# A change to a kernel

A Trainium2 kernel in raw Bass. Each change is traced through the code before it is run; then its result is given, and at the end why.

## The inputs

From the reference program:

~~~python
kernel_name = 'mk_decoder_preln_d2_seqx_r8_2d64e8'
~~~

The reference program's inputs, by name, type and shape:

~~~text
x: float32 [32, 64, 128]
ctx_512: float32 [32, 64, 64]
itok_BxS2xS_0_7: int32 [32, 64, 64]
L0_attn_wq: float32 [128, 128]
L0_attn_bq: float32 [128]
L0_attn_wk: float32 [128, 128]
L0_attn_bk: float32 [128]
L0_attn_wv: float32 [128, 128]
L0_attn_bv: float32 [128]
L0_attn_wo: float32 [128, 128]
L0_attn_bo: float32 [128]
L0_xattn_Wq: float32 [128, 1024]
L0_xattn_Wk: float32 [64, 1024]
L0_xattn_Wv: float32 [64, 1024]
L0_xattn_Wo: float32 [1024, 128]
L0_xattn_bo: float32 [128]
L0_ffn_W1: float32 [128, 32]
L0_ffn_b1: float32 [32]
L0_ffn_W2: float32 [32, 8]
L0_ffn_b2: float32 [8]
L0_ffn_Wa: float32 [8, 128, 512]
L0_ffn_Wb: float32 [8, 512, 128]
L1_attn_Wq: float32 [128, 128]
L1_attn_Wk: float32 [128, 128]
L1_attn_Wv: float32 [128, 128]
L1_attn_Wo: float32 [128, 128]
L1_attn_norm_w: float32 [16]
L1_xattn_proj_in: float32 [8, 256, 128]
L1_xattn_proj_out: float32 [8, 128, 256]
L1_ffn_Wr: float32 [128, 16]
L1_ffn_br: float32 [16]
L1_ffn_W1: float32 [16, 128, 512]
L1_ffn_W3: float32 [16, 128, 512]
L1_ffn_W2: float32 [16, 512, 128]
L1_ffn_gamma: float32 [16, 128]
L1_ffn_beta: float32 [16, 128]
~~~

## The kernel

This version passes the check below. Parts that the changes do not touch are left out, as marked.

~~~python
from contextlib import ExitStack
import numpy as np
import concourse.bass as bass
from concourse import mybir
from concourse.alu_op_type import AluOpType as ALU
ACT = mybir.ActivationFunctionType
AX = mybir.AxisListType
F32 = mybir.dt.float32
I32 = mybir.dt.int32
U32 = mybir.dt.uint32
F32R = mybir.dt.float32r
B, S, D = 32, 64, 128
P = 128
T = B * S // P
EPS = 1e-5
H0, DH0 = 16, 8
HX, DX = 16, 64
CD = 64
JX = HX * CD // P
E0, F0, K0, R0 = 8, 512, 3, 32
H1, D1 = 8, 16
EX, FX = 8, 256
E1, F1, K1 = 16, 512, 2
SLOTS = (K1 * B * S + E1 * (P - 1)) // P
CAP = T * P
SPARE_ROW = E1 * CAP
IDLE = K1 * B * S
CONST_WIDTHS = [P, P + H0, H1, P, P, E1, SLOTS, E1, K1 * T, 1]
G = 4
# ... lines 30 to 35 stand in the diff
ZHALVES = 2 * ZSLOTS
C0, CX, C1 = F0 // P, FX // P, F1 // P
ZONE_LAG, ENS_LAG = 5, 9
ZONE_PART, ENS_PART = E0 * F0 // T, EX * FX // T
class Tally:
    def __init__(self, sem, unit=1):
        self.sem, self.unit, self.n = sem, unit, 0
    def on(self, instruction):
        instruction.then_inc(self.sem, self.unit)
        self.n += self.unit
        return self.n
class NormSemaphores:
    def __init__(self, sem, name):
        self.moments, self.root, self.normed = sem(f"{name}_moments"), sem(f"{name}_root"), sem(f"{name}_normed")
        self.turned, self.moved = sem(f"{name}_turned"), sem(f"{name}_moved")
class Norm:
    def __init__(self, sems, base, buffers, turn, h_of, hT_of, rounds=False):
        self.h, self.stat, self.mv, self.ve, self.rstd = buffers
        self.turn, self.h_of, self.hT_of, self.rounds = turn, h_of, hT_of, rounds
        self.moments, self.root = sems.moments, sems.root
        self.normed, self.turned, self.moved, self.base = sems.normed, sems.turned, sems.moved, base
def build(nc, a, out):
    a = dict(a)
    a["routed_rows"] = nc.dram_tensor("routed_rows", (SPARE_ROW + P, D + 1), F32, kind="Internal").ap()
    a["answers"] = nc.dram_tensor("answers", (IDLE + SLOTS * P, D), F32, kind="Internal").ap()
    ctx = ExitStack()
    with ctx:
        def sem(name):
            return ctx.enter_context(nc.semaphore(name))
        def sb(name, shape, dt=F32, at=None):
            return (at or ctx).enter_context(nc.sbuf_tensor(name, shape, dt))
        def twice(name, shape, dt=F32, at=None):
            return [sb(f"{name}{u}", shape, dt, at) for u in range(2)]
        def row(src, parts=P):
            return src.rearrange("(o n) -> o n", o=1).to_broadcast([parts, src.shape[0]])
        PE, DVE, ACTE, POOL, SP = nc.tensor, nc.vector, nc.scalar, nc.gpsimd, nc.sync
        banks = ctx.enter_context(nc.psum_tensor("banks", [P, 8, 512], F32))
        bank = [banks[:, k, :] for k in range(8)]
        X = sb("X", [P, T, D])
# ... lines 75 to 77 left out
        cut = iter(np.cumsum([0] + CONST_WIDTHS).tolist())
        ident, same_head0, head_of1, causal, before, ids, slot_start, first_rows, places_of, idle_place = (
            consts[:, c:c + w] for c, w in zip(cut, CONST_WIDTHS))
# ... lines 81 to 91 left out
        wpi, wpo = sb("wpi", [P, EX, FX]), sb("wpo", [P, EX, CX, D])
# ... lines 93 to 96 left out
        picked, gate = sb("picked", [P, G, S]), sb("gate", [P, T, EX])
# ... lines 98 to 127 left out
        zslot_row, zslot_zone = sb("zslot_row", [1, ZHALVES], U32, at=w3), sb("zslot_zone", [1, ZSLOTS], U32, at=w3)
        zslot_w = sb("zslot_w", [P, ZSLOTS], at=w3)
        zx = twice("zx", [P, 2, P], at=w3)
        zhid, zhidT = twice("zhid", [P, F0], at=w3), twice("zhidT", [P, C0, P], at=w3)
        zy, YT = twice("zy", [P, D], at=w3), sb("YT", [P, B * S], at=w3)
        w3.close()
        wz.close()
        w13 = sb("w13", [P, 2, E1 * F1])
        wpi_high, wpi_low = sb("wpi_high", [P, EX, FX]), sb("wpi_low", [P, EX, FX])
        rows = twice("rows", [P, G, K1, D + 1])
        lg, both = sb("lg", [P, G, E1]), sb("both", [P, G, E1])
        hots = [sb(f"hot{k}", [P, G, E1]) for k in range(K1)]
        earlier = sb("earlier", [P, G + 1, E1])
        rk = sb("rk", [P, K1, G])
        best8, best8_at, best8_f = sb("best8", [P, T, 8]), sb("best8_at", [P, G, 8], U32), sb("best8_f", [P, K1, G])
        row_at = sb("row_at", [P, K1, G], U32)
        place = sb("place", [P, G, E1])
        shares = sb("shares", [P, K1, T])
        next_row = sb("next_row", [P, E1])
        ones = sb("ones", [P, P])
        stat4, mv4, ve4, rstd4 = sb("stat4", [P, G, 6]), sb("mv4", [P, G, 2]), sb("ve4", [P, G]), sb("rstd4", [P, G])
        taken8, taken_step = sb("taken8", [1, E1 + 1]), sb("taken_step", [1, E1])
        hT4 = chosen[:].rearrange("p t s -> p (t s)")[:, 0:G * P].bitcast(F32).rearrange("p (t n) -> p t n", t=G)
        size, end, gap, size_i = sb("size", [1, E1]), sb("end", [1, E1]), sb("gap", [1, E1]), sb("size_i", [1, E1], I32)
        slot_ef = sb("slot_ef", [1, SLOTS])
        slot_e, slot_g, slot_row = (sb(n, [1, SLOTS], U32) for n in ("slot_e", "slot_g", "slot_row"))
        w4 = ExitStack()
        kT, qT = twice("kT", [P, P], at=w4), twice("qT", [P, P], at=w4)
        v1 = [sb(f"v1_{u}", [P, H1, 2 * D1], at=w4) for u in range(3)]
        in_hid = [t[:].rearrange("p c n -> p (c n)") for t in ghid]
        q4 = [t[:, 8 * P:12 * P].rearrange("p (s i) -> p s i", s=4) for t in in_hid]
        sm = [t[:, 12 * P:16 * P].rearrange("p (h i) -> p h i", h=H1) for t in in_hid]
        in_weight = weight[:].rearrange("p t k -> p (t k)")
        in_chosen = chosen[:].rearrange("p t k -> p (t k)").bitcast(F32)
# ... lines 162 to 167 stand in the diff
        eps_col = o_tok[0][:, S + 16:S + 17]
        w4.close()
        w6 = ExitStack()
        xg, yn = twice("xg", [P, D + 1], at=w6), [sb(f"yn{u}", [P, D], at=w6) for u in range(ANSWERS)]
        places, answer_at = sb("places", [P, SLOTS], at=w6), [sb(f"answer_at{u}", [P, 1], U32, at=w6) for u in range(ANSWERS)]
        aside, gb = twice("aside", [P, 1], at=w6), twice("gb", [P, 2 * D], at=w6)
        w6.close()
        silu = [t[:, 0, :] for t in ghid]
        prodT = [t[:, 1, :].rearrange("p (c n) -> p c n", n=P) for t in ghid]
        got = w13[:].rearrange("p k f -> p (k f)")[:, 0:T * K1 * D].rearrange("p (t k d) -> p t k d", k=K1, d=D)
        pe_end, dve_end, act_end, pool_end = sem("pe_end"), sem("dve_end"), sem("act_end"), sem("pool_end")
        first_ld, cx_ld, r_ld = Tally(sem("first_loaded"), 16), Tally(sem("cross_weights_loaded"), 16), Tally(sem("router_loaded"), 16)
        a_ld, t_ld = Tally(sem("causal_weights_loaded"), 16), Tally(sem("router1_loaded"), 16)
        zones_ld, ens_ld = Tally(sem("zone_weights_loaded"), 16), Tally(sem("ensemble_weights_loaded"), 16)
        experts_ld, narrow_ld = Tally(sem("expert_weights_loaded"), 16), Tally(sem("expert_second_weights_loaded"), 16)
        g_ld = Tally(sem("gates_loaded"), 16)
        out_st, padded = Tally(sem("stored"), 16), Tally(sem("rows_padded"), 16)
        filled = Tally(sem("filled"))
        folded, fold_moved_v, fold_moved_a = sem("folded"), sem("fold_moved_by_vector"), sem("fold_moved_by_scalar")
        stream_norms, store_norms = NormSemaphores(sem, "stream_norm"), NormSemaphores(sem, "store_norm")
        n0 = Norm(stream_norms, 0, norm_sets[0], bank[0][:, 0:P], lambda n: norm_sets[0][0][n % 2][:], lambda n: hT[n % 2][:])
        n0_added = sem("n0_added")
        q_made, kv_made, parts_made, biased = (sem(n) for n in ("q_made", "kv_made", "map_parts_made", "kv_biased"))
        mapped, sums_made, sums_masked, applied, divided0 = (sem(n) for n in ("mapped", "sums_made", "sums_masked", "applied", "divided0"))
        o_turned0, o_moved0, projected0, streamed0 = (sem(n) for n in ("o_turned0", "o_moved0", "projected0", "streamed0"))
        nx = Norm(stream_norms, T, norm_sets[0], bank[6][:, 0:P], lambda n: norm_sets[0][0][n % 2][:], lambda n: hT[n % 2][:])
        nz = Norm(store_norms, 0, norm_sets[1], bank[6][:, P:2 * P], lambda n: norm_sets[1][0][n % 2][:], lambda n: HT[:, n, :], rounds=True)
        nx_added, nz_added, nz_lowered, nz_pooled = sem("nx_added"), sem("nz_added"), sem("nz_lowered"), sem("nz_pooled")
        keys_in, vals_in = [sem(f"keys_in{u}") for u in range(2)], [sem(f"vals_in{u}") for u in range(2)]
        queried, q_moved, scored, shifted, raised = (sem(n) for n in ("queried", "q_moved", "scored", "shifted", "raised"))
        summed, shared, p_turned, p_moved = (sem(n) for n in ("summed", "shared", "p_turned", "p_moved"))
        mixed, mix_moved, projectedx, streamedx = (sem(n) for n in ("mixed", "mix_moved", "projectedx", "streamedx"))
        wza_rounded, wza_lowered = sem("wza_rounded"), sem("wza_lowered")
        z_step, z_raised, z_hid, z_logits = Tally(sem("zone_step")), sem("zone_raised"), sem("zone_hid"), sem("zone_logits")
        z_tanh, pad_made, z_ranked, z_listed = sem("zone_tanh"), sem("pad_made"), sem("zone_ranked"), sem("zone_slots_listed")
        z_picked, z_widened, z_gated, z_turned, z_moved = (sem(n) for n in ("z_picked", "z_widened", "z_gated", "z_turned", "z_moved"))
        z_narrowed, z_weighed, z_y_turned, z_added = (sem(n) for n in ("z_narrowed", "z_weighed", "z_y_turned", "z_added"))
        z_back, z_streamed = sem("z_back"), sem("z_streamed")
        gate_step = sem("gate_step")
        n1 = Norm(stream_norms, 2 * T, norm_sets[0], bank[3][:, 3 * P:4 * P], lambda n: norm_sets[0][0][n % 2][:], lambda n: hT[n % 2][:])
        ne = Norm(store_norms, T, norm_sets[1], bank[7][:, 0:P], lambda n: norm_sets[1][0][n % 2][:], lambda n: HT[:, n, :], rounds=True)
        ne_lowered = sem("ne_lowered")
        wo1_scaled = sem("wo1_scaled")
        causal_made, qkv_made, qkv_moved, spread, scored1, masked = (sem(n) for n in (
            "causal_made", "qkv_made", "qkv_moved", "spread", "scored1", "masked"))
        mixed1, taken1, squared1, summed1, rooted1, root_spread = (sem(n) for n in (
# ... lines 214 to 220 stand in the diff
        rows_in, affine_in = [sem(f"rows_in{u}") for u in range(2)], [sem(f"affine_in{u}") for u in range(2)]
        answered = [sem(f"answered{u}") for u in range(ANSWERS)]
        x_turned, x_moved, noted, addressed = (sem(n) for n in ("x_turned", "x_moved", "noted", "addressed"))
        gate_up, value_up, gated, product = (sem(n) for n in ("gate_up", "value_up", "gated", "product"))
        h_turned, h_moved, narrowed1 = sem("h_turned"), sem("h_moved"), sem("narrowed1")
        y_moments, y_root, y_centred, y_done = (sem(n) for n in ("y_moments", "y_root", "y_centred", "y_done"))
        arrived = [Tally(sem(f"answers_loaded{i}"), 16) for i in range(PIECES)]
        added = sem("added")
        def run(step, n, count=T):
            if 0 <= n < count:
                step(n)
        def ends(engine, k):
            engine.wait_ge(pe_end, k)
            engine.wait_ge(dve_end, k)
            engine.wait_ge(act_end, k)
            engine.wait_ge(pool_end, k)
        def norm_moments(z, n):
            if n > 1:
                DVE.wait_ge(z.normed, z.base + n - 1)
                DVE.wait_ge(z.moments, 3 * (z.base + n - 1))
            DVE.bn_stats(z.stat[n % 2][:], X[:, n, :]).then_inc(z.moments, 1)
        def norm_gather(z, n):
            DVE.wait_ge(z.moments, 3 * (z.base + n) + 1)
            if n > 1:
                DVE.wait_ge(z.normed, z.base + n - 1)
            DVE.bn_aggr(z.mv[n % 2][:], z.stat[n % 2][:]).then_inc(z.moments, 1)
        def norm_invert(z, n):
            DVE.wait_ge(z.moments, 3 * (z.base + n) + 2)
            if n > 1:
                DVE.wait_ge(z.root, z.base + n - 1)
            DVE.tensor_scalar(z.ve[n % 2][:], z.mv[n % 2][:, 1:2], EPS, None, ALU.add).then_inc(z.moments, 1)
        def norm_root(z, n):
            POOL.wait_ge(z.moments, 3 * (z.base + n + 1))
# ... lines 254 to 256 left out
        def norm_apply(z, n):
# ... lines 258 to 261 left out
            DVE.tensor_scalar(z.h_of(n), X[:, n, :], z.mv[n % 2][:, 0:1], z.rstd[n % 2][:, 0:1],
# ... lines 263 to 268 left out
        def norm_move(z, n):
            ACTE.wait_ge(z.turned, z.base + n + 1)
            dst = z.hT_of(n)
            ACTE.activation(dst.bitcast(F32R) if z.rounds else dst, z.turn, ACT.Copy).then_inc(z.moved, 1)
        zeroed = 4
        def sync_first():
            first_ld.on(SP.dma_start(X[:], a["x"].rearrange("b s d -> (b s) d").rearrange("(t p) d -> p t d", p=P)))
# ... lines 276 to 407 left out
        def lin_stream(n):
            DVE.wait_ge(projected0, n + 1)
            DVE.wait_ge(n0_added, n + 1)
            DVE.tensor_tensor(X[:, n, :], X[:, n, :], bank[6][:, 0:P], ALU.add).then_inc(streamed0, 1)
# ... lines 412 to 435 left out
        def lin_turn_move(n):
# ... lines 437 to 439 left out
            ACTE.activation(oT[n % 2][:], bank[5][:, 0:P], ACT.Copy).then_inc(o_moved0, 1)
# ... lines 441 to 459 left out
        def lin_add(n):
            POOL.wait_ge(n0.normed, n0.base + n + 1)
            POOL.tensor_tensor(X[:, n, :], X[:, n, :], bo0[:], ALU.add).then_inc(n0_added, 1)
# ... lines 463 to 483 left out
        def scalar_fold():
            ends(ACTE, 1)
            ACTE.wait_ge(folded, JX)
            for k in range(2):
                ACTE.activation(wvo[:, 4 * k:4 * k + 4, :], bank[2 + k][:].rearrange("p (j n) -> p j n", j=4), ACT.Copy).then_inc(fold_moved_a, 1)
# ... lines 489 to 556 left out
        def cross_shift(n):
            u = n % 2
            for k in range(2):
# ... lines 560 to 564 left out
                DVE.tensor_reduce(top[u][:, heads], s, AX.X, ALU.max).then_inc(shifted, 1)
# ... lines 566 to 568 left out
        def cross_share(n):
            u = n % 2
            for k in range(2):
# ... lines 572 to 575 left out
                DVE.tensor_reduce(tot[u][:, heads], pr[u][:, heads, :], AX.X, ALU.add).then_inc(summed, 1)
                DVE.wait_ge(summed, 4 * n + 2 * k + 1)
                DVE.reciprocal(tot[u][:, heads], tot[u][:, heads]).then_inc(summed, 1)
        def cross_stream(n):
            DVE.wait_ge(projectedx, n + 1)
            DVE.wait_ge(nx_added, n + 1)
            DVE.tensor_tensor(X[:, n, :], X[:, n, :], bank[7][:, 0:D], ALU.add).then_inc(streamedx, 1)
# ... lines 583 to 593 left out
        def zone_lower(n):
            DVE.wait_ge(nz.moved, nz.base + n + 1)
            DVE.tensor_tensor(HT_low[:, n, :].bitcast(F32R), nz.turn, HT[:, n, :], ALU.subtract).then_inc(nz_lowered, 1)
            DVE.tensor_reduce(pooled[:, 2 * n:2 * n + 2], nz.turn.rearrange("p (b n) -> p b n", b=2), AX.X, ALU.add).then_inc(nz_pooled, 1)
# ... lines 598 to 622 left out
        def cross_raise(n):
            for k in range(2):
                heads = slice(8 * k, 8 * k + 8)
                ACTE.wait_ge(shifted, 4 * n + 2 * k + 2)
                ACTE.activation(pr[n % 2][:, heads, :], pr[n % 2][:, heads, :], ACT.Exp, scale=DX ** -0.5).then_inc(raised, 1)
        def cross_turn_move(n):
            for k in range(2):
# ... lines 630 to 632 left out
                ACTE.activation(prT[n % 2][:, 4 * k:4 * k + 4, :], bank[4 + k][:].rearrange("p (j n) -> p j n", j=4),
                                ACT.Copy).then_inc(p_moved, 1)
        def cross_mix_move(n):
            for b in range(2):
# ... lines 637 to 639 left out
                ACTE.activation(ov[n % 2][:, :, b * S:(b + 1) * S], bank[4 + b][:].rearrange("p (j n) -> p j n", j=JX),
                                ACT.Copy).then_inc(mix_moved, 1)
        def cross_query_move(n):
            for k in range(2):
# ... lines 644 to 646 left out
                ACTE.activation(qx[n % 2][:, 4 * k:4 * k + 4, :], bank[k][:].rearrange("p (j n) -> p j n", j=4),
                                ACT.Copy).then_inc(q_moved, 1)
# ... lines 649 to 658 left out
        def cross_add(n):
            POOL.wait_ge(nx.normed, nx.base + n + 1)
            POOL.tensor_tensor(X[:, n, :], X[:, n, :], box[:], ALU.add).then_inc(nx_added, 1)
        def zone_add(n):
            POOL.wait_ge(nz.normed, nz.base + n + 1)
            POOL.tensor_tensor(X[:, n, :], X[:, n, :], norm_sets[1][0][n % 2][:], ALU.add).then_inc(nz_added, 1)
# ... lines 665 to 761 left out
        def tensor_zones():
# ... lines 763 to 774 left out
            for g in range(GROUPS):
# ... lines 776 to 786 left out
        def zone_move(n):
# ... lines 788 to 790 left out
            ACTE.activation(zhidT[n % 2][:], bank[2 + n % 2][:].rearrange("p (c n) -> p c n", c=C0), ACT.Copy).then_inc(z_moved, 1)
        def zone_weigh(n):
# ... lines 793 to 795 left out
            ACTE.activation(zy[n % 2][:], bank[4 + n % 2][:, 0:D], ACT.Copy, scale=zslot_w[:, n:n + 1]).then_inc(z_weighed, 1)
        def scalar_zones():
# ... lines 798 to 800 left out
            ACTE.activation(rh[:], bank[6][0:R0, 0:B], ACT.Tanh, bias=rb1[:, 0:1], scale=1.0 / S).then_inc(z_tanh, 1)
# ... lines 802 to 811 left out
        def vector_zone_routes():
# ... lines 813 to 834 left out
            z.on(DVE.tensor_reduce(both0[:], hots0[:].rearrange("b k e -> b e k"), AX.X, ALU.add))
# ... lines 836 to 854 left out
            z.on(DVE.tensor_reduce(half_at[:], hots0[:], AX.X, ALU.add))
            DVE.wait_ge(z_raised, 1)
            z.on(DVE.tensor_reduce(one[:], best[:, first3], AX.X, ALU.add))
# ... lines 858 to 877 left out
        def gate_make(g, e, n):
# ... lines 879 to 884 left out
            DVE.tensor_reduce(gate[:, tiles, e:e + 1], picked[:], AX.X, ALU.add).then_inc(gate_step, 1)
        def vector_zones():
# ... lines 887 to 890 left out
            gates = [(g, e) for g in range(GROUPS) for e in range(E0)]
# ... lines 892 to 898 left out
            for g in range(GROUPS):
                tiles = slice(g * G, (g + 1) * G)
                DVE.wait_ge(z_back, g + 1)
                DVE.tensor_tensor(X[:, tiles, :], X[:, tiles, :], bank[g][:].rearrange("p (t d) -> p t d", t=G), ALU.add).then_inc(z_streamed, 1)
# ... lines 903 to 931 left out
        ups, narrows = banks[:, 0:2, :], bank[2]
# ... lines 933 to 937 left out
        TICKS = ENS_FROM + GROUPS * EX + 1
# ... lines 939 to 951 left out
        def expert_at(tick, step):
            n = tick - ENS_FROM
            if 0 <= n < GROUPS * EX:
                step(n // EX, n % EX, n)
# ... lines 956 to 977 left out
        def causal_mix(n):
            PE.wait_ge(masked, n + 1)
            for r in range(2):
                for q in range(4):
                    for b in range(2):
                        h = 2 * q + r
                        m = PE.matmul(mixes1[32 * q:32 * q + 32, b, chunk(r)], v1[n % 3][chunk(b), h, :], sm[n % 2][chunk(b), h, :],
                                      start=True, stop=True)
            m.then_inc(mixed1, 1)
        def causal_sum(n):
            PE.wait_ge(squared1, 2 * n + 2)
            if n > 0:
                PE.wait_ge(divided1, n)
            if n > 1:
                PE.wait_ge(streamed1, n - 1)
            for r in range(2):
                m = PE.matmul(sums1[:, 4 * r:4 * r + 4], sq1[n % 2][:, r].rearrange("p b i -> p (b i)"), pair_mean, start=True, stop=True)
            m.then_inc(summed1, 1)
        def causal_spread_root(n):
            PE.wait_ge(inverted1, n + 1)
            if n > 0:
                PE.wait_ge(streamed1, n)
            for r in range(2):
                for q in range(4):
                    m = PE.matmul(spread1[32 * q:32 * q + 32, r * P:(r + 1) * P], rt1[n % 2][:, 4 * r + q:4 * r + q + 1].to_broadcast([P, 32]),
                                  ident, start=True, stop=True)
            m.then_inc(root_spread, 1)
        def causal_out(n):
            PE.wait_ge(divided1, n + 1)
            PE.wait_ge(rooted1, min(n + 2, T))
            for r in range(2):
                m = PE.matmul(out1, on1[n % 2][:, r].rearrange("p b i -> p (b i)"), wo1[:, r, :], start=(r == 0), stop=(r == 1))
            m.then_inc(projected1, 1)
# ... lines 1011 to 1017 stand in the diff
                    PE.wait_ge(r_step.sem, r_at[g - 1, "chosen"])
                elif g > 1:
                    PE.wait_ge(r_step.sem, r_at[g - 2, "placed"])
            if n > 0:
                PE.wait_ge(ne_lowered, n)
            norm_turn(ne, n)
        def ens_widen(g, e, n):
            if e == 0:
                PE.wait_ge(ne.moved, ne.base + G * (g + 1))
                PE.wait_ge(ne_lowered, G * (g + 1))
            if n == 0:
                PE.wait_ge(wpi_lowered, T)
            for c in range(CX):
                if n > 0:
                    PE.wait_ge(e_raised, CX * (n - 1) + c + 1)
                f, tiles = slice(c * P, (c + 1) * P), slice(g * G, (g + 1) * G)
                PE.matmul(ups[:, c, :], wpi_high[:, e, f].bitcast(F32R), HT[:, tiles, :].bitcast(F32R), start=True, stop=False)
                PE.matmul(ups[:, c, :], wpi_low[:, e, f].bitcast(F32R), HT[:, tiles, :].bitcast(F32R), start=False, stop=False)
                PE.matmul(ups[:, c, :], wpi_high[:, e, f].bitcast(F32R), HT_low[:, tiles, :].bitcast(F32R), start=False, stop=True).then_inc(e_widened, 1)
# ... lines 1037 to 1043 stand in the diff
                                  start=(c == 0), stop=(c == CX - 1))
            m.then_inc(e_narrowed, 1)
        def route_turn(g, half, tick):
            if g > 0:
                PE.wait_ge(r_scored, g)
            if g < 2:
                PE.wait_ge(ne_lowered, through(tick))
                if g > 0:
                    PE.wait_ge(r_step.sem, r_at[g - 1, "placed"])
                if half:
                    PE.wait_ge(r_moved, 2 * g + half)
            else:
                PE.wait_ge(streamed1, T)
            for t in (2 * half, 2 * half + 1) if g < 2 else range(G):
                PE.wait_ge(r_step.sem, r_at[g, "normed"] - G + 1 + t)
                m = PE.transpose(turns_of(g, t), rows[g % 2][:, t, 0, 0:D], ident)
            m.then_inc(r_turned, 1)
        def route_score(g, tick):
            PE.wait_ge(ne_lowered, through(tick))
            PE.wait_ge(r_moved, moves_of[g] + (2 if g < 2 else 1))
            if g > 0:
                PE.wait_ge(r_step.sem, r_at[g - 1, "placed"])
            for t in range(G):
                m = PE.matmul(logits[:, t, :], hT4[:, t, :], wr[:], start=True, stop=True)
            m.then_inc(r_scored, 1)
        def route_rank(g, tick):
            PE.wait_ge(ne_lowered, through(tick))
            PE.wait_ge(r_step.sem, r_at[g, "chosen"])
            PE.matmul(flat(counts), ones[:], flat(earlier[:]), start=True, stop=False)
            PE.matmul(flat(ranks), before, flat(both[:]), start=False, stop=True).then_inc(r_ranked, 1)
        def tensor_layer():
            ends(PE, 4)
            PE.wait_ge(a_ld.sem, a_ld.n)
            PE.wait_ge(filled.sem, filled.n)
# ... lines 1078 to 1082 left out
            for k in range(TICKS):
                g, e = divmod(k - ENS_FROM, EX)
                middle, last = 0 < g < GROUPS - 1, g == GROUPS - 1
# ... lines 1086 to 1090 left out
                expert_at(k, ens_widen)
# ... lines 1092 to 1094 left out
                expert_at(k - 1, ens_narrow)
# ... lines 1096 to 1100 left out
                tile_at(k, ENS_LAG, ens_turn)
                if middle and e == 4:
                    route_score(g - 1, k)
                if middle and e == 6 or last and e == 4:
                    route_rank(g - 1, k)
        def ens_moments(n):
            DVE.wait_ge(streamed1, n + 1)
            norm_moments(ne, n)
            norm_gather(ne, n)
            norm_invert(ne, n)
        def causal_moments(n):
            norm_moments(n1, n)
            norm_gather(n1, n)
            norm_invert(n1, n)
        def causal_mask(n):
            DVE.wait_ge(scored1, n + 1)
            if n > 1:
                DVE.wait_ge(mixed1, n - 1)
            DVE.tensor_tensor(sm[n % 2].rearrange("p (g s) i -> p g s i", g=2), scores1.rearrange("p g (s i) -> p g s i", s=4),
                              causal_half.unsqueeze(1).unsqueeze(1).to_broadcast([P, 2, 4, S]), ALU.mult).then_inc(masked, 1)
        def causal_invert(n):
            DVE.wait_ge(rooted1, n + 1)
            DVE.reciprocal(rt1[n % 2], rt1[n % 2]).then_inc(inverted1, 1)
        def causal_divide(n):
            DVE.wait_ge(root_spread, n + 1)
            DVE.wait_ge(taken1, n + 1)
            if n > 1:
                DVE.wait_ge(projected1, n - 1)
            DVE.tensor_tensor(on1[n % 2].rearrange("p r b i -> p (r b i)"), o1[n % 2].rearrange("p r b i -> p (r b i)"), spread1,
                              ALU.mult).then_inc(divided1, 1)
        def causal_stream(n):
            DVE.wait_ge(projected1, n + 1)
            DVE.tensor_tensor(X[:, n, :], X[:, n, :], out1, ALU.add).then_inc(streamed1, 1)
        def ens_lower(n):
# ... lines 1135 to 1151 stand in the diff
                z.on(DVE.bn_stats(stat4[:, t, :], X[:, g * G + t, :]))
            for t in range(G):
                DVE.wait_ge(z.sem, z.n - G + 1)
                z.on(DVE.bn_aggr(mv4[:, t, :], stat4[:, t, :]))
            DVE.wait_ge(z.sem, z.n)
            z.on(DVE.tensor_scalar(ve4[:], mv4[:, :, 1], EPS, None, ALU.add))
            r_at[g, "moments"] = z.n
        def route_apply(g):
            z = r_step
            if g > 1:
                DVE.wait_ge(rows_sent, (g - 1) * K1 * G * 16)
                DVE.wait_ge(r_copied, g - 1)
            DVE.wait_ge(r_rooted, g + 1)
            for t in range(G):
                z.on(DVE.tensor_scalar(rows[g % 2][:, t, 0, 0:D], X[:, g * G + t, :], mv4[:, t, 0:1], rstd4[:, t:t + 1],
                                       ALU.subtract, ALU.mult))
            r_at[g, "normed"] = z.n
            z.on(DVE.tensor_copy(rows[g % 2][:, :, :, D], places_of.rearrange("p (t k) -> p t k", k=K1)[:, g * G:(g + 1) * G, :]))
        def route_choose(g):
            z = r_step
            DVE.wait_ge(r_scored, g + 1)
            DVE.wait_ge(z.sem, z.n)
            z.on(DVE.tensor_tensor(lg[:], logits, over_e(br[:]), ALU.add))
            DVE.wait_ge(z.sem, z.n)
            for t in range(G):
                z.on(DVE.max(best8[:, g * G + t, :], lg[:, t, :]))
            for t in range(G):
                DVE.wait_ge(z.sem, z.n - G + 1)
                z.on(DVE.max_index(best8_at[:, t, :], best8[:, g * G + t, :], lg[:, t, :]))
            DVE.wait_ge(z.sem, z.n)
            z.on(DVE.tensor_copy(best8_f[:], best8_at[:, :, 0:K1].rearrange("p t k -> p k t")))
            DVE.wait_ge(z.sem, z.n)
            for k in range(K1):
                z.on(DVE.tensor_tensor(hots[k][:], over_e(ids), best8_f[:, k, :].unsqueeze(2).to_broadcast([P, G, E1]), ALU.is_equal))
# ... lines 1186 to 1191 left out
        def route_place(g):
# ... lines 1193 to 1199 left out
            for k in range(K1):
                DVE.wait_ge(z.sem, z.n - K1 + 1)
                z.on(DVE.tensor_reduce(rk[:, k, :], hots[k][:], AX.X, ALU.add))
# ... lines 1203 to 1208 left out
        def vector_slots(first, count):
# ... lines 1210 to 1233 left out
            z.on(DVE.tensor_reduce(slot_ef[:, 0:count], past, AX.X, ALU.add))
# ... lines 1235 to 1239 left out
            z.on(DVE.tensor_reduce(slot_ef[:, 0:count], past, AX.X, ALU.add))
# ... lines 1241 to 1257 left out
        def vector_layer():
# ... lines 1259 to 1270 left out
            for k in range(TICKS):
                g, e = divmod(k - ENS_FROM, EX)
                middle, last = 0 < g < GROUPS - 1, g == GROUPS - 1
# ... lines 1274 to 1285 left out
                expert_at(k - 1, ens_stream)
# ... lines 1287 to 1299 left out
        def causal_project_move(n):
            u = n % 2
            ACTE.wait_ge(qkv_made, n + 1)
            if n > 1:
                ACTE.wait_ge(spread, n - 1)
                ACTE.wait_ge(scored1, n - 1)
            ACTE.activation(qT[u][:], bank[3][:, 0:P], ACT.Copy).then_inc(qkv_moved, 1)
            ACTE.activation(kT[u][:], bank[3][:, P:2 * P], ACT.Copy).then_inc(qkv_moved, 1)
            if n > 2:
                ACTE.wait_ge(mixed1, n - 2)
            ACTE.activation(v1[n % 3][:, :, 0:D1], bank[3][:, 2 * P:3 * P].rearrange("p (h d) -> p h d", h=H1), ACT.Copy).then_inc(qkv_moved, 1)
        def causal_square(n):
            ACTE.wait_ge(mixed1, n + 1)
            if n > 1:
                ACTE.wait_ge(summed1, n - 1)
                ACTE.wait_ge(divided1, n - 1)
            ACTE.activation(o1[n % 2].rearrange("p r b i -> p b r i"), mixes1.rearrange("p b (r i) -> p b r i", r=2), ACT.Copy).then_inc(taken1, 1)
            ACTE.wait_ge(taken1, n + 1)
            ACTE.activation(sq1[n % 2].rearrange("p r b i -> p (r b i)"), o1[n % 2].rearrange("p r b i -> p (r b i)"), ACT.Square).then_inc(squared1, 1)
            ACTE.wait_ge(squared1, 2 * n + 1)
            flat_sq = sq1[n % 2].rearrange("p r b i -> p (r b i)")
            ACTE.activation(flat_sq, flat_sq, ACT.Relu, bias=is_sum[:, 2:3]).then_inc(squared1, 1)
        def causal_root(n):
            ACTE.wait_ge(summed1, n + 1)
            if n > 1:
                ACTE.wait_ge(root_spread, n - 1)
            ACTE.activation(rt1[n % 2], sums1, ACT.Sqrt, scale=EPS, bias=eps_col).then_inc(rooted1, 1)
        wpi_f, wpi_hf, wpi_lf = (w[:].rearrange("p e f -> p (e f)") for w in (wpi, wpi_high, wpi_low))
        def ens_round(n):
            part = slice(n * ENS_PART, (n + 1) * ENS_PART)
            ACTE.activation(wpi_hf[:, part].bitcast(F32R), wpi_f[:, part], ACT.Copy).then_inc(wpi_rounded, 1)
        def ens_raise(g, e, n):
            for c in range(CX):
                ACTE.wait_ge(e_widened, CX * n + c + 1)
# ... lines 1334 to 1339 stand in the diff
                ACTE.wait_ge(r_scored, g)
            tiles = slice(2 * half, 2 * half + 2) if g < 2 else slice(0, G)
            turned = bank[7][:, P:3 * P] if g < 2 else bank[6]
            ACTE.activation(hT4[:, tiles, :], turned.rearrange("p (t n) -> p t n", n=P), ACT.Copy).then_inc(r_moved, 1)
        def route_copy(g):
            ACTE.wait_ge(r_step.sem, r_at[g, "normed"])
            if g > 1:
                ACTE.wait_ge(rows_sent, (g - 1) * K1 * G * 16)
            ACTE.activation(rows[g % 2][:, :, 1, 0:D], rows[g % 2][:, :, 0, 0:D], ACT.Copy).then_inc(r_copied, 1)
        def scalar_layer():
            ends(ACTE, 4)
            ACTE.preload_act_table(ACT.Sqrt)
            ACTE.wait_ge(a_ld.sem, a_ld.n)
            ACTE.wait_ge(filled.sem, filled.n)
            ACTE.wait_ge(ens_ld.sem, ens_ld.n)
            ACTE.wait_ge(causal_made, 9)
            for k in range(TICKS):
                g, e = divmod(k - ENS_FROM, EX)
                middle, last = 0 < g < GROUPS - 1, g == GROUPS - 1
                tile_at(k, 2, causal_project_move)
                run(ens_round, k)
                expert_at(k, ens_raise)
                tile_at(k, 4, causal_square)
                tile_at(k, 5, causal_root)
                tile_at(k, 1, causal_norm_move)
                if middle and e in (2, 3):
                    route_move(g - 1, e - 2)
                if last and e == 1:
                    route_move(g - 1)
# ... lines 1369 to 1374 stand in the diff
            POOL.wait_ge(qkv_moved, 3 * n + 1)
            if n > 1:
                POOL.wait_ge(scored1, n - 1)
            POOL.tensor_tensor(q4[u], qT[u][:].unsqueeze(1).to_broadcast([P, 4, P]),
                               quarter_of.unsqueeze(2).to_broadcast([P, 4, P]), ALU.mult).then_inc(spread, 1)
        def ens_remainder(n):
# ... lines 1381 to 1386 stand in the diff
                POOL.wait_ge(r_step.sem, r_at[g - 1, "normed"])
            POOL.tensor_tensor(rstd4[:], ve4[:], neghalf[:, 0:G], ALU.pow).then_inc(r_rooted, 1)
        def route_send(g, tiles=range(G)):
            POOL.wait_ge(r_step.sem, r_at[g, "placed"] - 1)
            POOL.wait_ge(r_copied, g + 1)
            for t in tiles:
                for k in range(K1):
                    POOL.indirect_dma_start(a["routed_rows"], bass.IndirectOffsetOnAxis(ap=row_at[:, k, t:t + 1], axis=0),
                                            rows[g % 2][:, t, k, :], None).then_inc(rows_sent, 16)
        def pool_causal_tables():
            h = head_of1.rearrange("p (q r) -> p r q", r=2)
            POOL.tensor_tensor(causal_half, causal[:, 0:S], causal[:, S:P], ALU.add).then_inc(causal_made, 1)
            POOL.tensor_tensor(quarter_of, head_of1[:, 0:4], head_of1[:, 4:8], ALU.add).then_inc(causal_made, 1)
            POOL.tensor_tensor(pairs_of, h[:, 0, :], h[:, 1, :], ALU.add).then_inc(causal_made, 1)
            POOL.tensor_tensor(is_sum[:, 1:3], h[:, 1, 0:2], h[:, 1, 2:4], ALU.add).then_inc(causal_made, 1)
            POOL.wait_ge(causal_made, 4)
            POOL.tensor_tensor(is_sum[:, 0:1], is_sum[:, 1:2], is_sum[:, 2:3], ALU.add).then_inc(causal_made, 1)
            POOL.wait_ge(causal_made, 5)
            POOL.tensor_scalar(is_sum[:, 3:4], is_sum[:, 0:1], 1.0 / D1 - 1.0 / D1 / EPS, 1.0 / D1 / EPS, ALU.mult, ALU.add).then_inc(causal_made, 1)
            POOL.tensor_scalar(is_sum[:, 2:3], is_sum[:, 0:1], -1.0, None, ALU.mult).then_inc(causal_made, 1)
            POOL.tensor_scalar(eps_col, neghalf[:, 0:1], -2.0 * EPS, None, ALU.mult).then_inc(causal_made, 1)
            POOL.wait_ge(causal_made, 6)
            POOL.tensor_tensor(pair_mean, pairs_of, is_sum[:, 3:4].to_broadcast([P, 4]), ALU.mult).then_inc(causal_made, 1)
        def pool_values():
            ends(POOL, 4)
            for v in v1:
                filled.on(POOL.memset(v[:], 1.0))
        def pool_layer():
            POOL.wait_ge(ens_ld.sem, ens_ld.n)
            POOL.wait_ge(padded.sem, padded.n)
            for k in range(TICKS):
                g, e = divmod(k - ENS_FROM, EX)
                tile_at(k, 0, lambda n: norm_root(n1, n))
                tile_at(k, 2, causal_spread)
                tile_at(k, 8, lambda n: norm_root(ne, n))
                run(ens_remainder, k)
                if 0 < g < GROUPS and e == 0:
# ... lines 1424 to 1429 stand in the diff
            return engine.value_load(table[0:1, n:n + 1], min_val=0, max_val=last)
        def expert_of(engine, kind, n):
            return zone_numbers(engine, kind, slot_e, n, 1, (E1 - 1) * F1)[0]
        def slots_listed(engine, n):
            if n == 0:
                engine.wait_ge(r_step.sem, r_at["slots", 0])
            if n == WHOLE:
                engine.wait_ge(r_step.sem, r_at["slots", WHOLE])
        def slot_turn(n):
            u = n % 2
            PE.wait_ge(rows_in[u], 16 * (n // 2 + 1))
            if n > 1:
# ... lines 1442 to 1448 stand in the diff
            PE.wait_ge(x_moved, n + 1)
            if n > 1:
                PE.wait_ge(product, n - 1)
            PE.matmul(bank[2 * u][:], hT[u][:], w13[:, 0, bass.ds(e, F1)], start=True, stop=True).then_inc(gate_up, 1)
            PE.matmul(bank[2 * u + 1][:], hT[u][:], w13[:, 1, bass.ds(e, F1)], start=True, stop=True).then_inc(value_up, 1)
        def slot_turn_hidden(n):
            PE.wait_ge(product, n + 1)
# ... lines 1456 to 1462 stand in the diff
        def slot_narrow(n, e):
            PE.wait_ge(h_moved, n + 1)
            if n > 0:
                PE.wait_ge(y_centred, n)
            for c in range(C1):
                m = PE.matmul(bank[5][:, 0:D], prodT[n % 2][:, c, :], narrow_mem[:, bass.ds(e + c * D, D)], start=(c == 0), stop=(c == C1 - 1))
            m.then_inc(narrowed1, 1)
        def tensor_experts():
            last = GROUPS - 1
            PE.wait_ge(experts_ld.sem, experts_ld.n)
            PE.wait_ge(narrow_ld.sem, narrow_ld.n)
            e = {}
            for m in range(SLOTS + 5):
                run(lambda n: slot_narrow(n, e[n]), m - 4, SLOTS)
                run(slot_turn, m - 1, SLOTS)
                if 0 <= m - 2 < SLOTS:
                    slots_listed(PE, m - 2)
                    e[m - 2] = expert_of(PE, mybir.EngineType.PE, m - 2)
                run(slot_turn_hidden, m - 3, SLOTS)
                if m == 2:
                    route_turn(last, 0, TICKS)
                run(lambda n: slot_widen(n, e[n]), m - 2, SLOTS)
                if m == 3:
                    route_score(last, TICKS)
                if m == 4:
                    route_rank(last, TICKS)
        def slot_x_move(n):
            ACTE.wait_ge(x_turned, n + 1)
            if n > 1:
                ACTE.wait_ge(value_up, n - 1)
            ACTE.activation(hT[n % 2][:], bank[2 * (n % 2)][:, 0:P], ACT.Copy).then_inc(x_moved, 1)
        def slot_gate(n):
            ACTE.wait_ge(gate_up, n + 1)
            if n > 1:
                ACTE.wait_ge(h_turned, n - 1)
            else:
                ACTE.wait_ge(e_narrowed, GROUPS * EX)
            ACTE.activation(silu[n % 2], bank[2 * (n % 2)][:], ACT.Silu).then_inc(gated, 1)
        def slot_hidden_move(n):
# ... lines 1502 to 1504 left out
            ACTE.activation(prodT[n % 2], bank[4][:].rearrange("p (c n) -> p c n", c=C1), ACT.Copy).then_inc(h_moved, 1)
        def scalar_experts():
            last = GROUPS - 1
# ... lines 1508 to 1551 left out
        def vector_experts():
            last = GROUPS - 1
# ... lines 1554 to 1583 left out
        def pool_experts():
            last = GROUPS - 1
# ... lines 1586 to 1594 left out
        def slot_load(n):
# ... lines 1596 to 1598 left out
            if n == 0:
                SP.wait_ge(rows_sent, (GROUPS - 1) * K1 * G * 16)
            if n == WHOLE:
                SP.wait_ge(rows_sent, GROUPS * K1 * G * 16)
# ... lines 1603 to 1626 left out
        def sync_answers():
# ... lines 1628 to 1630 left out
            for i in range(PIECES):
                SP.wait_ge(added, 2 * PIECE * (i + 1))
                out_st.on(SP.dma_start(o_view[:, piece(i), :], X[:, piece(i), :]))
# ... lines 1634 to 1645 left out
        def vector_answers():
# ... lines 1647 to 1655 left out
            for i in range(PIECES):
                DVE.wait_ge(arrived[i].sem, 16)
                for k in range(K1):
                    for t in range(i * PIECE, (i + 1) * PIECE):
                        if k:
                            DVE.wait_ge(added, done - PIECE + 1)
                        DVE.scalar_tensor_tensor(out=X[:, t, :], in0=got[:, t, k, :], scalar=shares[:, k, t:t + 1], in1=X[:, t, :],
# ... lines 1663 to 1709 left out
~~~

## The check

Each version is built for the chip and then run in the instruction-level simulator with its race detector on. The run must end, and the outputs must be finite and agree with the reference within bounds. A version can fail by a data race, a semaphore race, a deadlock, NaN or inf, wrong values, a read of memory that it has not written, or a refusal by the build. The simulator fills memory that was never written with NaN and refuses most reads of bytes that still belong to an earlier tile. The race detector takes semaphore waits and drains, with what follows from them, as order. Queue order serves between TensorE's matmuls and transposes, except in the row-tile case below; on another engine it does not order a compute instruction's write after an earlier compute instruction's read, whatever the distance. It also counts as data races, when nothing orders them, two engines on one PSUM bank and 32-partition quadrant, reads included; two matmuls from different row tiles of one tiling mode into one bank and quadrant; and two Pool instructions in which different Q7 cores both read or both write the same 16 partitions, the cores being counted from each operand's start partition. A wait on an engine's compute instruction covers its earlier compute instructions. Most reads of SBUF or PSUM bytes last written under another tensor's name are refused, padding included.

## Change 1, to the kernel above

~~~diff
--- before.py
+++ after.py
@@ -30,6 +30,7 @@
 GROUPS = T // G
 WHOLE = -(-((GROUPS - 1) * G * P * K1 - E1 * (P - 1)) // P)
 PIECE = 2
+BY_DVE = G - 1
 ANSWERS = 4
 PIECES = T // PIECE
 ZSLOTS = (K0 * B + E0) // 2
@@ -162,6 +163,7 @@
         sq1, o1, on1 = ([m.rearrange("p (r b i) -> p r b i", r=2, b=2) for m in two] for two in (
             (in_weight[:, 0:2 * P], in_chosen[:, 4 * P:6 * P]), (in_weight[:, 2 * P:4 * P], in_chosen[:, 6 * P:8 * P]),
             (in_weight[:, 4 * P:6 * P], picked[:].rearrange("p t k -> p (t k)"))))
+        scaled = [in_weight[:, 6 * P:7 * P], in_weight[:, 7 * P:8 * P]]
         rt1 = [m[:] for m in twice("rt1_", [P, H1], at=w4)]
         causal_half = o_tok[0][:, 0:S]
         quarter_of, pairs_of, is_sum, pair_mean = (o_tok[0][:, S + 4 * k:S + 4 * k + 4] for k in range(4))
@@ -214,7 +216,8 @@
             "mixed1", "taken1", "squared1", "summed1", "rooted1", "root_spread"))
         inverted1, divided1, projected1, streamed1 = (sem(n) for n in ("inverted1", "divided1", "projected1", "streamed1"))
         wpi_rounded, wpi_lowered = sem("wpi_rounded"), sem("wpi_lowered")
-        e_widened, e_raised, e_narrowed, e_streamed = (sem(n) for n in ("e_widened", "e_raised", "e_narrowed", "e_streamed"))
+        e_widened, e_raised, e_narrowed, e_streamed, e_scaled, e_added = (sem(n) for n in (
+            "e_widened", "e_raised", "e_narrowed", "e_streamed", "e_scaled", "e_added"))
         rows_sent, r_scored, r_raised, r_ranked, r_copied = (sem(n) for n in ("rows_sent", "r_scored", "r_raised", "r_ranked", "r_copied"))
         r_rooted, r_turned, r_moved = sem("r_rooted"), sem("r_turned"), sem("r_moved")
         r_step = Tally(sem("route_step"))
@@ -1011,7 +1014,9 @@
         def ens_turn(n):
             g, e = divmod(2 * n + ENS_LAG - ENS_FROM, EX)
             if g > 0:
-                PE.wait_ge(r_moved, 2 * (g - 1) + (e > 2) + (e >= 3))
+                moves = 2 * (g - 1) + (2 if e > 2 else 0)
+                if moves:
+                    PE.wait_ge(r_moved, moves)
                 if e > 6:
                     PE.wait_ge(r_step.sem, r_at[g - 1, "placed"])
                 elif e > 4:
@@ -1037,7 +1042,8 @@
         def ens_narrow(g, e, n):
             PE.wait_ge(e_raised, CX * n + CX)
             if n > 0:
-                PE.wait_ge(e_streamed, G * n)
+                PE.wait_ge(e_streamed, BY_DVE * n)
+                PE.wait_ge(e_scaled, n)
             for j in range(G):
                 for c in range(CX):
                     m = PE.matmul(narrows[:, j * P:(j + 1) * P], ghid[e % 2][:, c, j * P:(j + 1) * P], wpo[:, e, c, :],
@@ -1135,17 +1141,18 @@
             DVE.wait_ge(ne.moved, ne.base + n + 1)
             DVE.tensor_tensor(HT_low[:, n, :].bitcast(F32R), ne.turn, HT[:, n, :], ALU.subtract).then_inc(ne_lowered, 1)
         def ens_stream(g, e, n):
-            DVE.wait_ge(e_narrowed, n + 1)
+            DVE.wait_ge(e_scaled, n + 1)
             DVE.wait_ge(streamed1, G * (g + 1))
             if n > 0:
-                DVE.wait_ge(e_streamed, G * n)
-            for j in range(G):
+                DVE.wait_ge(e_streamed, BY_DVE * n)
+            for j in range(BY_DVE):
                 t = g * G + j
                 DVE.scalar_tensor_tensor(out=X[:, t, :], in0=narrows[:, j * P:(j + 1) * P], scalar=gate[:, t, e:e + 1], in1=X[:, t, :],
                                          op0=ALU.mult, op1=ALU.add).then_inc(e_streamed, 1)
         def route_begin(g):
             z = r_step
-            DVE.wait_ge(e_streamed, G * EX * (g + 1))
+            DVE.wait_ge(e_streamed, BY_DVE * EX * (g + 1))
+            DVE.wait_ge(e_added, EX * (g + 1))
             if g > 0:
                 DVE.wait_ge(z.sem, z.n)
             for t in range(G):
@@ -1334,6 +1341,12 @@
                 if n > 1 and c == 0:
                     ACTE.wait_ge(e_narrowed, n - 1)
                 ACTE.activation(ghid[n % 2][:, c, :], ups[:, c, :], ACT.Relu).then_inc(e_raised, 1)
+        def ens_scale(g, e, n):
+            t = g * G + BY_DVE
+            ACTE.wait_ge(e_narrowed, n + 1)
+            if n > 1:
+                ACTE.wait_ge(e_added, n - 1)
+            ACTE.activation(scaled[n % 2], narrows[:, BY_DVE * P:], ACT.Copy, scale=gate[:, t, e:e + 1]).then_inc(e_scaled, 1)
         def route_move(g, half=0):
             ACTE.wait_ge(r_turned, moves_of[g] + half + 1)
             if g > 0:
@@ -1369,6 +1382,7 @@
                 tile_at(k, ENS_LAG, lambda n: norm_move(ne, n))
                 if middle and e == 3 or last and e == 2:
                     route_copy(g - 1)
+                expert_at(k - 1, ens_scale)
             ACTE.preload_act_table(ACT.Silu)
         def causal_spread(n):
             u = n % 2
@@ -1381,6 +1395,13 @@
             part = slice(n * ENS_PART, (n + 1) * ENS_PART)
             POOL.wait_ge(wpi_rounded, n + 1)
             POOL.tensor_tensor(wpi_lf[:, part].bitcast(F32R), wpi_f[:, part], wpi_hf[:, part], ALU.subtract).then_inc(wpi_lowered, 1)
+        def ens_add(g, e, n):
+            t = g * G + BY_DVE
+            POOL.wait_ge(e_scaled, n + 1)
+            POOL.wait_ge(streamed1, G * (g + 1))
+            if n > 0:
+                POOL.wait_ge(e_added, n)
+            POOL.tensor_tensor(X[:, t, :], X[:, t, :], scaled[n % 2], ALU.add).then_inc(e_added, 1)
         def route_root(g):
             POOL.wait_ge(r_step.sem, r_at[g, "moments"])
             if g > 0:
@@ -1424,6 +1445,7 @@
                     route_root(g - 1)
                 if 1 < g < GROUPS and e < G:
                     route_send(g - 2, (e,))
+                expert_at(k - 1, ens_add)
                 if g == GROUPS - 1 and e == 5:
                     route_send(g - 1)
         def number_of(engine, table, n, last):
@@ -1442,7 +1464,8 @@
                 PE.wait_ge(gated, n - 1)
             else:
                 PE.wait_ge(e_raised, GROUPS * EX * CX)
-                PE.wait_ge(e_streamed, GROUPS * EX * G)
+                PE.wait_ge(e_streamed, GROUPS * EX * BY_DVE)
+                PE.wait_ge(e_scaled, GROUPS * EX)
             PE.transpose(bank[2 * u][:, 0:P], xg[u][:, 0:D], ident).then_inc(x_turned, 1)
         def slot_widen(n, e):
             u = n % 2
@@ -1456,7 +1479,7 @@
             if n > 0:
                 PE.wait_ge(h_moved, n)
             else:
-                PE.wait_ge(e_streamed, GROUPS * EX * G)
+                PE.wait_ge(e_streamed, GROUPS * EX * BY_DVE)
             for c in range(C1):
                 m = PE.transpose(bank[4][:, c * P:(c + 1) * P], silu[n % 2][:, c * P:(c + 1) * P], ident)
             m.then_inc(h_turned, 1)
~~~

### Trace

1. The diff, hunk by hunk.
 - Constants: `BY_DVE = G - 1`, which is 3.
 - Buffers: `scaled`, two [P, 128] views of `in_weight`, columns 6P:7P and 7P:8P.
 - Semaphores: `e_scaled`, `e_added`.
 - `ens_turn`: the `r_moved` wait is rewritten.
 - `ens_narrow`: waits `e_streamed` 3n and `e_scaled` n before writing bank 2.
 - `ens_stream`: waits `e_scaled` n+1, handles three tiles of four, and counts by 3. `route_begin`: waits `e_streamed` 24(g+1) and `e_added` 8(g+1).
 - `ens_scale` (ScalarE): bank 2 columns 384:512 to `scaled[n % 2]`.
 - `scalar_layer`: calls it at the end of a tick for k-1.
 - `ens_add` (Pool): adds `scaled[n % 2]` into `X[:, 4g+3, :]`.
 - `pool_layer`: calls it for k-1 after `route_root` and the first `route_send`.
 - `slot_turn`, `slot_turn_hidden`: final counts 96 for `e_streamed` and 32 for `e_scaled`.

2. `ens_turn`. Does the rewrite weaken a wait? The old expression gives 2(g-1) for e <= 2 and 2(g-1)+2 for e >= 3. The new one gives the same numbers. Only the wait for zero (g = 1, e <= 2) is dropped, and a wait for zero orders nothing. Closed.

3. `scaled` storage. `sq1`, `o1` and `on1` use `in_weight` columns 0:6P, so 6P:8P overlaps none of them. The declaration of `weight` is left out, so its width is not confirmed. `chosen` is addressed up to 8P through a parallel view. Each half is written by `ens_scale` before `ens_add` reads it. For reuse, `ens_scale` n = 2 waits `e_added` 1, meaning add 0 finished; n = 31 waits 30, meaning add 29 finished, and both use half 1. The reuse count is right.

4. Bank 2 conflicts. ScalarE reads columns 384:512 and VectorE reads 0:384 on all four quadrants. The Trainium skill's PSUM page counts two engines reading one bank and quadrant as a collision. `DVE.wait_ge(e_scaled, n + 1)` puts the VectorE read of trip n after the ScalarE read. ScalarE's read n+1 waits `e_narrowed` n+2. The matmuls behind that waited for `e_streamed` 3(n+1), so all three VectorE reads of trip n are over. For PE, narrow n = 1 needs `e_streamed` 3 and `e_scaled` 1, and n = 31 needs 93 and 31. Ordered at the first, middle and last trips.

5. Legality of the operands. ScalarE reads fp32 PSUM and writes SBUF, with `scale=gate[:, t, e:e + 1]` a [128,1] pointer, which the ScalarE page allows. Pool's `tensor_tensor` has SBUF operands only and touches no PSUM. `gate` is written in `gate_make` through `vector_zones`, and `scalar_layer` begins with `ends(ACTE, 4)`. The exact end increment is left out, but the printed structure gives the order.

6. `X[:, 4g+3, :]` has moved from VectorE to Pool. Can Pool overwrite it before the ensemble norm has read it? `ens_widen` for group g waits `ne.moved` at base + 4(g+1), which follows the norm apply of tile 4g+3. The chain then runs widen, raise, narrow, scale and `POOL.wait_ge(e_scaled, n + 1)`. The causal stream write is covered by `POOL.wait_ge(streamed1, G * (g + 1))`. Successive adds are ordered by `e_added` n. The later reader, `bn_stats` in `route_begin`, waits `e_added` 8(g+1). No race here.

7. Expert handover. There are 32 trips, so `e_streamed` ends at 96 and `e_scaled` at 32. `slot_turn` n = 0 waits for both before bank 0 is used, and slot 1 comes later on PE with bank 2. `slot_turn_hidden` n = 0 drops only to the new count of 96. These counts can be met if every trip runs.

8. Can the Pool stream itself reach every `ens_add`? Its per-tick order is `norm_root`, `causal_spread`, `norm_root`, `ens_remainder`, then `if 0 < g < GROUPS and e == 0: route_root(g - 1)`, then `route_send`, and only then `expert_at(k - 1, ens_add)`.
 - Tick k - ENS_FROM = 1: g = 0, e = 1, and `ens_add` n = 0 is issued.
 - Tick 7: g = 0, e = 7, and `ens_add` n = 6 is issued. When it finishes, `e_added` = 7.
 - Tick 8: `divmod(8, 8)` gives g = 1, e = 0. `route_root(0)` comes first. `ens_add` n = 7 follows it in the same tick.

9. What does `route_root(0)` need? It begins with `POOL.wait_ge(r_step.sem, r_at[g, "moments"])` for g = 0. In `route_begin(0)`, `r_at[g, "moments"] = z.n` is set after four `bn_stats`, four `bn_aggr` and the `tensor_scalar`, all counted on `r_step`. Before the first of them stands `DVE.wait_ge(e_added, EX * (g + 1))`, which is 8.
 - VectorE cannot increment `r_step` for those instructions until `e_added` reaches 8.
 - Only `ens_add` increments `e_added`, and its eighth increment belongs to n = 7.
 - `ens_add` n = 7 is behind `route_root(0)` on Pool, whose queue is strict FIFO by the Trainium skill's PSUM page.
 - Pool waits for VectorE's moments while VectorE waits for Pool's eighth add.

10. Does another path release it? The tick at which VectorE calls `route_begin` is in left-out lines. That does not matter, because the `e_added` wait is inside `route_begin` itself, before the nine increments of `route_begin(0)` that `r_at[0, "moments"]` counts. `r_step` is incremented on VectorE in program order, and no later VectorE instruction can pass the blocked wait. Neither PE nor ScalarE increments `e_added`. The old wait, `e_streamed` 32, depended on VectorE, PE and ScalarE only, so `route_root` before anything at k-1 on Pool was harmless. For g = 2 the same shape repeats: `route_root(1)` stands ahead of `ens_add` n = 15 while `route_begin(1)` needs 16.

11. ScalarE placement, briefly. `ens_scale` for k-1 follows `route_copy(g - 1)` at e = 3 of a middle group. `route_copy` needs the normed rows of g-1, for which eight adds of the previous group suffice. By then `ens_scale` n = 8g-1 was issued at e = 0. No cycle starts from `route_copy`. Whether the order of the causal steps on VectorE against `ens_stream` makes another cycle rests on left-out lines.

12. Weighing. The bank sharing, the reuse of `scaled` and the new Pool access to `X` are ordered by the added waits. The Pool program order is not sound: `route_root(0)` precedes `ens_add` n = 7, yet its wait depends on that add. This cycle holds on every schedule and is met at the first group boundary, before any output is stored. The forecast is a hang.

Verdict before the run: it deadlocks (chance of passing: 3 in 100).

### Result

The version deadlocked.

~~~text
DeadlockException: Deadlock detected!
simulate(): machine quiescent with 17 timeline(s) still parked — deadlock:
  core 0 I-11192: parked on SemWait { wait: SyncWait { sync_type: semaphore, id: 122, ant_name: Some("stream_norm_normed"), wait_mode: sem_ge_imm, wait_value: Some(45), wait_reg: None }, receive_overhead_ns: 12 }
  core 0 I-12344: parked on SemWait { wait: SyncWait { sync_type: semaphore, id: 123, ant_name: Some("stream_norm_turned"), wait_mode: sem_ge_imm, wait_value: Some(45), wait_reg: None }, receive_overhead_ns: 8 }
  core 0 I-12814: parked on SemWait { wait: SyncWait { sync_type: semaphore, id: 221, ant_name: Some("route_step"), wait_mode: sem_ge_imm, wait_value: Some(13), wait_reg: None }, receive_overhead_ns: 35 }
  core 0 I-17569: parked on SemWait { wait: SyncWait { sync_type: semaphore, id: 221, ant_name: Some("route_step"), wait_mode: sem_ge_imm, wait_value: Some(132), wait_reg: None }, receive_overhead_ns: 0 }
  core 0 I-9825: parked on SemWait { wait: SyncWait { sync_type: semaphore, id: 212, ant_name: Some("e_added"), wait_mode: sem_ge_imm, wait_value: Some(8), wait_reg: None }, receive_overhead_ns: 7 }
[cut]
~~~

## Why change 1 failed

Another version passed the same check. Against the failing version:

~~~diff
--- before.py
+++ after.py
@@ -1441,11 +1441,11 @@
                 tile_at(k, 2, causal_spread)
                 tile_at(k, 8, lambda n: norm_root(ne, n))
                 run(ens_remainder, k)
+                expert_at(k - 1, ens_add)
                 if 0 < g < GROUPS and e == 0:
                     route_root(g - 1)
                 if 1 < g < GROUPS and e < G:
                     route_send(g - 2, (e,))
-                expert_at(k - 1, ens_add)
                 if g == GROUPS - 1 and e == 5:
                     route_send(g - 1)
         def number_of(engine, table, n, last):
~~~

The message shows VectorE's side of the cycle: I-9825 is parked on `e_added` with wait value 8. That is `DVE.wait_ge(e_added, EX * (g + 1))` in `route_begin(0)`, with EX = 8.

Pool issues one `ens_add` per tick for k-1, so n = 7 falls in the tick where g = 1 and e = 0. In that tick `route_root(0)` stands first. It waits on `r_step` for `r_at[0, "moments"]`, which only instructions behind VectorE's blocked wait can supply. So `e_added` stays at 7. The wait on `route_step` for 13 is likely Pool's side. That fits if left-out lines count 4 steps before the 9 of `route_begin(0)`, but 13 could also be a "normed" value, and the message names no engine. The parked `stream_norm` waits for 45 fit VectorE's stop, since tile 12's normalisation (32 + 12 + 1) never comes.

The repair moves `expert_at(k - 1, ens_add)` ahead of `route_root` and `route_send`. The eighth add can then finish before Pool waits for the moments, which cures the cycle.

The deciding rule comes from the code's waits plus the Trainium skill's PSUM page, which says GpSimdE's queue is strict FIFO. A chip would hang too, because nothing can pass the parked Pool instruction; not run.

The trace in hindsight. The forecast was right. Steps 8 and 9 decided it: `e_added` reaches 7, `ens_add` n = 7 is behind `route_root(0)`, and VectorE needs 8, as the message prints.

Step 10 is false where it says the old wait "depended on VectorE, PE and ScalarE only". It also needed Pool: `ens_widen` waits `wpi_lowered` for T = 16, and the causal path needs `spread`. It was harmless because the old chain contained no Pool instruction queued behind `route_root(0)`.

The width of `weight` in step 3, the end increments in step 5 and the VectorE order in step 11 rested on left-out lines. The passing version keeps all three, so the result settles them for the simulator.

To carry over. When part of an accumulation moves to another in-order engine and a later step's wait counts it, check that the last counted instruction stands ahead, in that engine's program, of any wait which depends on that later step, especially at the group boundary where the work lags one tick.
